# Reordering the start-up work on the Vector and SP queues: hand-fetched rows against preparation of the triangular top-layer weights

A Trainium2 kernel in raw Bass, reviewed for correctness before it was run.

## The reference

~~~python
import numpy as np
import jax
import jax.numpy as jnp
def _softmax(x, axis=-1):
    return jax.nn.softmax(x, axis=axis)
def _gelu(x):
    return jax.nn.gelu(x, approximate=True)
def _silu(x):
    return jax.nn.silu(x)
def _sigmoid(x):
    return jax.nn.sigmoid(x)
def _layernorm(x, axis=-1, eps=1e-05):
    m = jnp.mean(x, axis=axis, keepdims=True)
    v = jnp.var(x, axis=axis, keepdims=True)
    return (x - m) / jnp.sqrt(v + eps)
def _scatter_add(tgt, idx, src, axis=0):
    return tgt.at[idx].add(src)
def _segment_sum(src, seg, n):
    return jax.ops.segment_sum(src, seg, n)
kernel_name = 'mk_rec_standalone_d1_rec_r8_3bae86'
def setup_inputs(seed: int=0):
    np.random.seed(seed)
    _w = jnp.asarray
    def _rec_inputs():
        import jax
        import jax.numpy as jnp
        _rk = jax.random.key(seed)
        r_dense_features = -0.00338568 + 1.0005 * jax.random.normal(jax.random.fold_in(_rk, 1), (2048, 13), jnp.float32)
        r_sparse_features = jnp.stack([jax.random.randint(jax.random.fold_in(jax.random.fold_in(_rk, 2), 0), (2048,), 2, 12500, jnp.int32), jax.random.randint(jax.random.fold_in(jax.random.fold_in(_rk, 2), 1), (2048,), 1, 99999, jnp.int32), jax.random.randint(jax.random.fold_in(jax.random.fold_in(_rk, 2), 2), (2048,), 0, 12500, jnp.int32), jax.random.randint(jax.random.fold_in(jax.random.fold_in(_rk, 2), 3), (2048,), 5, 12500, jnp.int32), jax.random.randint(jax.random.fold_in(jax.random.fold_in(_rk, 2), 4), (2048,), 20, 99993, jnp.int32), jax.random.randint(jax.random.fold_in(jax.random.fold_in(_rk, 2), 5), (2048,), 0, 99993, jnp.int32), jax.random.randint(jax.random.fold_in(jax.random.fold_in(_rk, 2), 6), (2048,), 2, 99999, jnp.int32), jax.random.randint(jax.random.fold_in(jax.random.fold_in(_rk, 2), 7), (2048,), 2, 99995, jnp.int32), jax.random.randint(jax.random.fold_in(jax.random.fold_in(_rk, 2), 8), (2048,), 0, 99999, jnp.int32), jax.random.randint(jax.random.fold_in(jax.random.fold_in(_rk, 2), 9), (2048,), 2, 99986, jnp.int32), jax.random.randint(jax.random.fold_in(jax.random.fold_in(_rk, 2), 10), (2048,), 4, 99999, jnp.int32), jax.random.randint(jax.random.fold_in(jax.random.fold_in(_rk, 2), 11), (2048,), 15, 99999, jnp.int32), jax.random.randint(jax.random.fold_in(jax.random.fold_in(_rk, 2), 12), (2048,), 0, 99989, jnp.int32), jax.random.randint(jax.random.fold_in(jax.random.fold_in(_rk, 2), 13), (2048,), 5, 99990, jnp.int32), jax.random.randint(jax.random.fold_in(jax.random.fold_in(_rk, 2), 14), (2048,), 2, 99996, jnp.int32), jax.random.randint(jax.random.fold_in(jax.random.fold_in(_rk, 2), 15), (2048,), 3, 99994, jnp.int32), jax.random.randint(jax.random.fold_in(jax.random.fold_in(_rk, 2), 16), (2048,), 0, 99998, jnp.int32), jax.random.randint(jax.random.fold_in(jax.random.fold_in(_rk, 2), 17), (2048,), 13, 99998, jnp.int32), jax.random.randint(jax.random.fold_in(jax.random.fold_in(_rk, 2), 18), (2048,), 10, 12498, jnp.int32), jax.random.randint(jax.random.fold_in(jax.random.fold_in(_rk, 2), 19), (2048,), 0, 99999, jnp.int32), jax.random.randint(jax.random.fold_in(jax.random.fold_in(_rk, 2), 20), (2048,), 0, 99995, jnp.int32), jax.random.randint(jax.random.fold_in(jax.random.fold_in(_rk, 2), 21), (2048,), 1, 99998, jnp.int32), jax.random.randint(jax.random.fold_in(jax.random.fold_in(_rk, 2), 22), (2048,), 1, 99997, jnp.int32), jax.random.randint(jax.random.fold_in(jax.random.fold_in(_rk, 2), 23), (2048,), 2, 99989, jnp.int32), jax.random.randint(jax.random.fold_in(jax.random.fold_in(_rk, 2), 24), (2048,), 6, 12500, jnp.int32), jax.random.randint(jax.random.fold_in(jax.random.fold_in(_rk, 2), 25), (2048,), 2, 99995, jnp.int32)], axis=1)
        return (r_dense_features, r_sparse_features)
    r_dense_features, r_sparse_features = _rec_inputs()
    def _L0_rec_setup():
        import jax, jax.numpy as jnp
        import numpy as np
        B = 2048
        NUM_DENSE = 13
        NUM_SPARSE = 26
        VOCAB = 12500
        EMB = 64
        MLP_DIMS = [512, 256, 64]
        TOP_OUT = 256
        TRIU_I, TRIU_J = np.triu_indices(NUM_SPARSE, k=1)
        key = jax.random.key(seed)
        ks = jax.random.split(key, 12)
        inp = {}
        inp['dense_features'] = jax.random.normal(ks[0], (B, NUM_DENSE), dtype=jnp.float32)
        inp['sparse_features'] = jax.random.randint(ks[1], (B, NUM_SPARSE), 0, VOCAB, dtype=jnp.int64)
        inp['tables'] = jax.random.normal(ks[2], (NUM_SPARSE, VOCAB, EMB), dtype=jnp.float32) * 0.01
        dims = [NUM_DENSE] + MLP_DIMS
        for li in range(3):
            fan_in = dims[li]
            inp[f'W{li}'] = jax.random.normal(ks[3 + li], (dims[li], dims[li + 1]), dtype=jnp.float32) / np.sqrt(fan_in)
            inp[f'b{li}'] = jnp.zeros((dims[li + 1],), dtype=jnp.float32)
        top_in = MLP_DIMS[-1] + NUM_SPARSE * (NUM_SPARSE - 1) // 2
        inp['Wt'] = jax.random.normal(ks[6], (top_in, TOP_OUT), dtype=jnp.float32) / np.sqrt(top_in)
        inp['bt'] = jnp.zeros((TOP_OUT,), dtype=jnp.float32)
        return inp
    _L0_rec_all = _L0_rec_setup()
    _L0_rec_in = {k: v for k, v in _L0_rec_all.items() if k in ('tables', 'W0', 'b0', 'W1', 'b1', 'W2', 'b2', 'Wt', 'bt')}
    del _L0_rec_all
    return {'r_dense_features': r_dense_features, 'r_sparse_features': r_sparse_features, 'L0_rec_tables': _L0_rec_in['tables'], 'L0_rec_W0': _L0_rec_in['W0'], 'L0_rec_b0': _L0_rec_in['b0'], 'L0_rec_W1': _L0_rec_in['W1'], 'L0_rec_b1': _L0_rec_in['b1'], 'L0_rec_W2': _L0_rec_in['W2'], 'L0_rec_b2': _L0_rec_in['b2'], 'L0_rec_Wt': _L0_rec_in['Wt'], 'L0_rec_bt': _L0_rec_in['bt']}
def reference(r_dense_features, r_sparse_features, L0_rec_tables, L0_rec_W0, L0_rec_b0, L0_rec_W1, L0_rec_b1, L0_rec_W2, L0_rec_b2, L0_rec_Wt, L0_rec_bt):
    import jax
    import jax.numpy as jnp
    def _L0_rec_ref(dense_features, sparse_features, tables, W0, b0, W1, b1, W2, b2, Wt, bt):
        import jax, jax.numpy as jnp
        import numpy as np
        B = 2048
        NUM_DENSE = 13
        NUM_SPARSE = 26
        VOCAB = 12500
        EMB = 64
        MLP_DIMS = [512, 256, 64]
        TOP_OUT = 256
        TRIU_I, TRIU_J = np.triu_indices(NUM_SPARSE, k=1)
        x = jax.nn.relu(dense_features @ W0 + b0)
        x = jax.nn.relu(x @ W1 + b1)
        dense_out = jax.nn.relu(x @ W2 + b2)
        emb = jax.vmap(lambda t, idx: t[idx], in_axes=(0, 1), out_axes=1)(tables, sparse_features)
        gram = jnp.einsum('bid,bjd->bij', emb, emb)
        interact = gram[:, TRIU_I, TRIU_J]
        features = jnp.concatenate([dense_out, interact], axis=1)
        return features @ Wt + bt
    y = _L0_rec_ref(r_dense_features, r_sparse_features, L0_rec_tables, L0_rec_W0, L0_rec_b0, L0_rec_W1, L0_rec_b1, L0_rec_W2, L0_rec_b2, L0_rec_Wt, L0_rec_bt)
    return y
_drawn_inputs = setup_inputs
def setup_inputs(seed=0):
    import zlib
    import numpy as np
    out = dict(_drawn_inputs(seed))
    spreads = {'L0_rec_b0': (0.0, 0.1),
     'L0_rec_b1': (0.0, 0.1),
     'L0_rec_b2': (0.0, 0.1),
     'L0_rec_bt': (0.0, 0.1)}
    factors = {'L0_rec_tables': 8.0}
    for name, (base, spread) in spreads.items():
        noise = np.random.default_rng([zlib.crc32(name.encode()), seed]).standard_normal(out[name].shape)
        drawn = base * np.exp(spread * noise) if base else spread * noise
        out[name] = jnp.asarray(drawn.astype(out[name].dtype))
    for name, factor in factors.items():
        out[name] = (out[name] * factor).astype(out[name].dtype)
    return out
~~~

## The kernel before

This version passed the check below.

~~~python
import concourse.bass as bass
from concourse import mybir
from contextlib import ExitStack
def bass_dlrm_forward(
    nc: bass.Bass,
    dense: bass.AP,
    sparse: bass.AP,
    tables: bass.AP,
    w0: bass.AP,
    b0: bass.AP,
    w1: bass.AP,
    b1: bass.AP,
    w2: bass.AP,
    b2: bass.AP,
    wt: bass.AP,
    bt: bass.AP,
    out: bass.AP,
):
    fp32 = mybir.dt.float32
    i32 = mybir.dt.int32
    u32 = mybir.dt.uint32
    ALU = mybir.AluOpType
    ACT = mybir.ActivationFunctionType
    P = 128
    B, ND = dense.shape
    F = sparse.shape[1]
    VOCAB, EMB = tables.shape[1], tables.shape[2]
    H0, H1, H2 = w0.shape[1], w1.shape[1], w2.shape[1]
    NO = wt.shape[1]
    US = 64
    NU = B // US
    NP = NU // 2
    UR = 4
    ROUNDS = NU // UR
    RS = UR * US
    NK = F // 2
    FP = 32
    SQ = P // FP
    NG = US // SQ
    HG = NG // 2
    NS = F // SQ + 1
    CHUNKS = [range(0, 8), range(8, 12), range(12, NK)]
    LAST = len(CHUNKS) - 1
    BANK = [0, 1, 0]
    BY_HAND = [4, 7, 10, 14, 17, 20, 23, 27, 30]
    LOADED = 32
    ROW = EMB * 4
    def col(t, g):
        return SQ * t + g - 2
    def first_slot(g):
        return 0 if col(0, g) > 0 else 1
    sparse_v = sparse.rearrange("(h s t) f -> s h t f", h=2, t=NP)
    out_v = out.rearrange("(m t) o -> m t o", t=NP)
    dense_v = dense.rearrange("(m t) d -> m t d", t=NP)
    tables_v = tables.rearrange("f v e -> (f v) e")
    tables_bytes = tables.rearrange("f v e -> (f v e)").bitcast(mybir.dt.uint8)
    ctx = ExitStack()
    with ctx:
        def sb(name, shape, dt=fp32):
            return ctx.enter_context(nc.sbuf_tensor(name, shape, dt))
        def pb(name, shape, dt=fp32):
            return ctx.enter_context(nc.psum_tensor(name, shape, dt))
        def sem(name):
            return ctx.enter_context(nc.semaphore(name))
        ident = sb("ident", [P, P])
        raw_idx = sb("raw_idx", [P, 2, NP, F], i32)
        wrap = sb("wrap", [P, NU, NK])
        capped = sb("capped", [P, NU, NK])
        wrapped = sb("wrapped", [P, NU, NK])
        field_base = sb("field_base", [P, 1, NK], i32)
        by_hand = sb("by_hand", [P, len(BY_HAND), EMB])
        hand_raw = sb("hand_raw", [NU, US, 2], i32)
        hand_wrap = sb("hand_wrap", [NU, US, 2])
        hand_capped = sb("hand_capped", [NU, US, 2])
        hand_wrapped = sb("hand_wrapped", [NU, US, 2])
        hand_row = sb("hand_row", [NU, US, 2])
        hand_off = sb("hand_off", [NU, 2 * US], u32)
        row_idx = sb("row_idx", [P, NU, NK], u32)
        emb = sb("emb", [P, UR, NK, EMB])
        embT = sb("embT", [P, 2, US, FP])
        gram = sb("gram", [P, 2, NS, P])
        x_sb = sb("x_sb", [P, NP, ND])
        xT = sb("xT", [ND, NP, P])
        w0_sb = sb("w0_sb", [ND, H0])
        w1_sb = sb("w1_sb", [P, H0 // P, H1])
        w2_sb = sb("w2_sb", [P, H1 // P, H2])
        b0_sb = sb("b0_sb", [P, H0 // P])
        b1_sb = sb("b1_sb", [P, H1 // P])
        b2_sb = sb("b2_sb", [H2, 1])
        wd_sb = sb("wd_sb", [H2 + 1, NO])
        w_tri = sb("w_tri", [FP, F - 1, NO])
        w_gram = sb("w_gram", [P, NS, NO])
        h0 = sb("h0", [P, H0 // P, RS])
        h1 = sb("h1", [P, H1 // P, RS])
        h2 = sb("h2", [H2 + 1, RS])
        out_sb = sb("out_sb", [P, 2, NO])
        rowsT_ps = [pb(f"rowsT_ps_{i}", [P, 4, 2, US]) for i in range(2)]
        gram_ps = pb("gram_ps", [P, NG, P])
        mlp_ps = [pb(f"mlp_ps{i}", [P, 512]) for i in range(2)]
        zeros_set = sem("zeros_set")
        ident_ready = sem("ident_ready")
        base_ready = sem("base_ready")
        idx_in = [sem("idx_in_first"), sem("idx_in_rest")]
        idx_step = sem("idx_step")
        idx_ready = sem("idx_ready")
        later_ready = sem("later_ready")
        hand_idx_in = sem("hand_idx_in")
        hand_idx_step = sem("hand_idx_step")
        hand_idx_ready = sem("hand_idx_ready")
        by_hand_in = [sem(f"by_hand_in_{i}") for i in range(len(BY_HAND))]
        tri_zeroed = sem("tri_zeroed")
        consts_set = sem("consts_set")
        x_in = sem("x_in")
        xT_in_psum = sem("xT_in_psum")
        xT_ready = sem("xT_ready")
        mlp_w_in = sem("mlp_w_in")
        tri_in = sem("tri_in")
        w_top_in = sem("w_top_in")
        rows_in = [[sem(f"rows_in_{j}_{c}") for c in range(len(CHUNKS))] for j in range(UR)]
        rowsT_in_psum = [sem(f"rowsT_in_psum_{c}") for c in range(len(CHUNKS))]
        embT_even = [sem(f"embT_even_{c}") for c in range(len(CHUNKS))]
        embT_odd = [sem(f"embT_odd_{c}") for c in range(len(CHUNKS))]
        gram_in_psum = sem("gram_in_psum")
        gram_evac_dve = sem("gram_evac_dve")
        gram_evac_act = sem("gram_evac_act")
        l0_in_psum = sem("l0_in_psum")
        l1_in_psum = sem("l1_in_psum")
        l2_in_psum = sem("l2_in_psum")
        h0_ready = sem("h0_ready")
        h1_ready = sem("h1_ready")
        h2_ready = sem("h2_ready")
        top_in_psum = [sem(f"top_in_psum_{q}") for q in range(2)]
        out_ready = [sem(f"out_ready_{q}") for q in range(2)]
        stored = [sem(f"stored_{q}") for q in range(2)]
        PARTS = [(0, UR), (UR, NU)]
        def tri_row(i):
            return H2 + i * (F - 1) - i * (i - 1) // 2
        def rowsT_evac(copy, c, odd, j):
            ks = CHUNKS[c]
            m = len(ks[odd::2])
            dst = embT[0:EMB, j % 2, :, 0:F].rearrange("p s (k x) -> p k x s", x=2)
            return copy(dst[:, ks.start + odd:ks.stop:2],
                        rowsT_ps[BANK[c]][odd * EMB:(odd + 1) * EMB, 0:m])
        BLOCKS = [(s, g) for s in range(SQ) for g in range(SQ)]
        DVE_BLOCKS, ACT_BLOCKS = BLOCKS[:8], BLOCKS[8:]
        def gram_evac(copy, blocks, j, half):
            q, c0, a0, a1 = j // 2, (j % 2) * US, half * HG, (half + 1) * HG
            for s, g in blocks:
                t0 = first_slot(g)
                src = s * (F - 1) + col(t0, g) - 1
                last = copy(
                    gram[FP * g:FP * (g + 1), q, t0:NS, c0 + a0 * SQ + s:c0 + a1 * SQ:SQ],
                    gram_ps[FP * s:FP * (s + 1), a0:a1, src:src + SQ * (NS - t0 - 1) + 1:SQ].rearrange("p a t -> p t a"))
            return last
        def wait_if_any(eng, semaphore, count):
            if not isinstance(count, int) or count > 0:
                eng.wait_ge(semaphore, count)
        block = ctx.enter_context(nc.Block())
        @block.sync
        def _(sp):
            sp.dma_start(raw_idx[0:US, :, 0:UR // 2, :], sparse_v[:, :, 0:UR // 2, :]).then_inc(idx_in[0], 16)
            for x in range(2):
                sp.dma_start(raw_idx[x * US:(x + 1) * US, :, UR // 2:NP, :], sparse_v[:, :, UR // 2:NP, :]).then_inc(
                    idx_in[1], 16)
            for h in range(2):
                sp.dma_start(hand_raw[h * NP:(h + 1) * NP, :, :], sparse_v[:, h, :, F - 2:F].rearrange(
                    "s t x -> t s x")).then_inc(hand_idx_in, 16)
            sp.dma_start(w1_sb[:, :, :], w1.rearrange("(c p) n -> p c n", p=P)).then_inc(mlp_w_in, 16)
            sp.dma_start(w2_sb[:, :, :], w2.rearrange("(c p) n -> p c n", p=P)).then_inc(mlp_w_in, 16)
            sp.dma_start(wd_sb[0:H2, :], wt[0:H2, :]).then_inc(w_top_in, 16)
            sp.dma_start(wd_sb[H2:H2 + 1, :], bt.rearrange("(a n) -> a n", a=1)).then_inc(w_top_in, 16)
            sp.wait_ge(tri_zeroed, 1)
            for i in range(F - 1):
                n = F - 1 - i
                sp.dma_start(w_tri[i:i + 1, i:F - 1, :],
                             wt[tri_row(i):tri_row(i) + n, :].rearrange("(a j) n -> a j n", a=1)).then_inc(tri_in, 16)
            def fetch_rows(i, first, stop):
                n = BY_HAND[i]
                at = n % 2 * NP + n // 2
                for c0 in range(first, stop, LOADED):
                    _, offs = nc.values_load_multi_w_load_instructions(
                        hand_off[at:at + 1, c0:c0 + LOADED], engines=[sp.engine], min_val=0,
                        max_val=(F * VOCAB - 1) * ROW,
                        skip_runtime_bounds_check_because="DVE has clamped the rows to their tables")
                    for c, off in enumerate(offs, c0):
                        row = c % 2 * US + c // 2
                        sp.dma_start(by_hand[row:row + 1, i, :].bitcast(mybir.dt.uint8),
                                     tables_bytes[bass.ds(off, ROW)].rearrange("(a e) -> a e", a=1)
                                     ).then_inc(by_hand_in[i], 16)
            sp.wait_ge(hand_idx_ready, 1)
            fetch_rows(0, 0, 64)
            sp.wait_ge(tri_in, 16 * (F - 1))
            for g in range(SQ):
                t0 = first_slot(g)
                sp.dma_start(w_gram[FP * g:FP * (g + 1), t0:NS, :],
                             w_tri[:, col(t0, g) - 1:F - 1:SQ, :]).then_inc(w_top_in, 16)
            fetch_rows(0, 64, P)
            for i in range(1, len(BY_HAND)):
                fetch_rows(i, 0, P)
            for q in range(2):
                sp.wait_ge(stored[q], 16 * ROUNDS)
        @block.gpsimd
        def _(pool):
            for x in range(2):
                nc.gpsimd.iota(field_base[x * US:(x + 1) * US, 0, :], pattern=[[2 * VOCAB, NK]],
                               base=x * VOCAB, channel_multiplier=0).then_inc(base_ready, 1)
            pool.wait_ge(base_ready, 2)
            pool.wait_ge(zeros_set, 1)
            nc.gpsimd.affine_select(out=ident[:, :], in_=ident[:, :], pattern=[[-1, P]], base=0,
                                    channel_multiplier=1, compare_op=ALU.not_equal, fill=1.0).then_inc(ident_ready, 1)
            def gather(r, j):
                wait_if_any(pool, rowsT_in_psum[LAST], r * UR + j + 1 - UR)
                if r == 1 and j == 0:
                    pool.wait_ge(later_ready, 1)
                nc.gpsimd.nop(nofuse=True)
                for c, ks in enumerate(CHUNKS):
                    if c == LAST and r * UR + j in BY_HAND:
                        continue
                    for k in ks:
                        nc.gpsimd.indirect_dma_start(
                            emb[:, j, k, :], None, tables_v[:, :],
                            bass.IndirectOffsetOnAxis(ap=row_idx[:, r * UR + j, k:k + 1], axis=0),
                        ).then_inc(rows_in[j][c], 16)
            pool.wait_ge(idx_ready, 1)
            for r in range(ROUNDS):
                for j in range(UR):
                    gather(r, j)
        @block.vector
        def _(dve):
            nc.vector.memset(ident[:, :], 0.0).then_inc(zeros_set, 1)
            nc.vector.memset(w_gram[:, 0, :], 0.0)
            steps = [0]
            for part, (u0, u1) in enumerate(PARTS):
                if part == 1:
                    nc.vector.memset(w_tri[:, :, :], 0.0).then_inc(tri_zeroed, 1)
                dve.wait_ge(idx_in[part], 32)
                halves = [(slice(x * US, (x + 1) * US),
                           raw_idx[x * US:(x + 1) * US, :, u0 // 2:u1 // 2, x:F:2].rearrange("s h t k -> s t h k"))
                          for x in range(2)]
                def by_unit(buf, rows):
                    return buf[rows, u0:u1, :].rearrange("s (t h) k -> s t h k", h=2)
                for rows, raw in halves:
                    nc.vector.tensor_scalar(by_unit(wrap, rows), raw, 0.0, float(VOCAB), ALU.is_lt, ALU.mult)
                    last = nc.vector.tensor_scalar(by_unit(capped, rows), raw, float(VOCAB - 1), None, ALU.min)
                last.then_inc(idx_step, 1)
                dve.wait_ge(idx_step, 2 * part + 1)
                nc.vector.tensor_tensor(wrapped[:, u0:u1, :], capped[:, u0:u1, :], wrap[:, u0:u1, :],
                                        ALU.add).then_inc(idx_step, 1)
                dve.wait_ge(idx_step, 2 * part + 2)
                if part == 0:
                    dve.wait_ge(base_ready, 2)
                dst = row_idx[:, u0:u1, :]
                nc.vector.scalar_tensor_tensor(
                    out=dst, in0=wrapped[:, u0:u1, :], scalar=0.0,
                    in1=field_base[:, :, :].to_broadcast([P, u1 - u0, NK]), op0=ALU.max,
                    op1=ALU.add).then_inc(idx_ready if part == 0 else later_ready, 1)
            dve.wait_ge(hand_idx_in, 32)
            nc.vector.tensor_scalar(hand_wrap[:, :, :], hand_raw[:, :, :], 0.0, float(VOCAB), ALU.is_lt, ALU.mult)
            nc.vector.tensor_scalar(hand_capped[:, :, :], hand_raw[:, :, :], float(VOCAB - 1), None,
                                    ALU.min).then_inc(hand_idx_step, 1)
            dve.wait_ge(hand_idx_step, 1)
            nc.vector.tensor_tensor(hand_wrapped[:, :, :], hand_capped[:, :, :], hand_wrap[:, :, :],
                                    ALU.add).then_inc(hand_idx_step, 1)
            dve.wait_ge(hand_idx_step, 2)
            for x in range(2):
                last = nc.vector.tensor_scalar(hand_row[:, :, x], hand_wrapped[:, :, x], 0.0,
                                               float((F - 2 + x) * VOCAB), ALU.max, ALU.add)
            last.then_inc(hand_idx_step, 1)
            dve.wait_ge(hand_idx_step, 3)
            nc.vector.tensor_scalar(hand_off[:, :], hand_row[:, :, :].rearrange("n s x -> n (s x)"), float(ROW),
                                    None, ALU.mult).then_inc(hand_idx_ready, 1)
            nc.vector.memset(embT[:, :, :, :], 0.0)
            nc.vector.memset(gram[:, :, 0, :], 0.0)
            nc.vector.memset(h2[H2:H2 + 1, :], 1.0).then_inc(consts_set, 1)
            dve.wait_ge(consts_set, 1)
            def embT_evac(r, j):
                n = r * UR + j
                wait_if_any(dve, gram_in_psum, (n - 1) * 2)
                for c in range(len(CHUNKS)):
                    dve.wait_ge(rowsT_in_psum[c], n + 1)
                    rowsT_evac(nc.vector.tensor_copy, c, 0, j).then_inc(embT_even[c], 1)
            def gram_blocks(r, j):
                if j % 2 == 0:
                    wait_if_any(dve, top_in_psum[j // 2], r)
                for half in range(2):
                    dve.wait_ge(gram_in_psum, (r * UR + j) * 2 + half + 1)
                    gram_evac(nc.vector.tensor_copy, DVE_BLOCKS, j, half).then_inc(gram_evac_dve, 1)
            def out_evac(r, q):
                dve.wait_ge(top_in_psum[q], r + 1)
                wait_if_any(dve, stored[q], r * 16)
                nc.vector.tensor_copy(out_sb[:, q, :], mlp_ps[q][:, 0:NO]).then_inc(out_ready[q], 1)
            def vector_round(r, first=False):
                for j in range(UR):
                    embT_evac(r, j)
                    if j == 0 and not first:
                        out_evac(r - 1, 1)
                    if j == 3:
                        out_evac(r, 0)
                    gram_blocks(r, j)
            vector_round(0, first=True)
            for r in range(1, ROUNDS):
                vector_round(r)
            out_evac(ROUNDS - 1, 1)
        @block.scalar
        def _(act):
            act.dma_start(raw_idx[US:P, :, 0:UR // 2, :], sparse_v[:, :, 0:UR // 2, :]).then_inc(idx_in[0], 16)
            act.dma_start(x_sb[:, :, :], dense_v).then_inc(x_in, 16)
            act.dma_start(w0_sb[:, :], w0).then_inc(mlp_w_in, 16)
            with nc.allow_non_contiguous_dma(reason="bias columns"):
                act.dma_start(b0_sb[:, :], b0.rearrange("(c p) -> p c", p=P)).then_inc(mlp_w_in, 16)
                act.dma_start(b1_sb[:, :], b1.rearrange("(c p) -> p c", p=P)).then_inc(mlp_w_in, 16)
                act.dma_start(b2_sb[:, :], b2.rearrange("(p c) -> p c", c=1)).then_inc(mlp_w_in, 16)
            for i in range(4):
                act.wait_ge(xT_in_psum, i + 1)
                nc.scalar.copy(xT[:, 4 * i:4 * i + 4, :], rowsT_ps[i % 2][0:ND, :, :, :]).then_inc(xT_ready, 1)
            act.wait_ge(consts_set, 1)
            act.wait_ge(mlp_w_in, 96)
            def embT_evac(r, j):
                n = r * UR + j
                wait_if_any(act, gram_in_psum, (n - 1) * 2)
                for c in range(len(CHUNKS)):
                    if len(CHUNKS[c]) > 1:
                        act.wait_ge(rowsT_in_psum[c], n + 1)
                        rowsT_evac(nc.scalar.copy, c, 1, j).then_inc(embT_odd[c], 1)
            def gram_blocks(r, j):
                if j % 2 == 0:
                    wait_if_any(act, top_in_psum[j // 2], r)
                for half in range(2):
                    act.wait_ge(gram_in_psum, (r * UR + j) * 2 + half + 1)
                    gram_evac(nc.scalar.copy, ACT_BLOCKS, j, half).then_inc(gram_evac_act, 1)
            def l0_evac(r):
                for half in range(2):
                    act.wait_ge(l0_in_psum, r * 2 + half + 1)
                    for m in range(2):
                        c = 2 * half + m
                        last = nc.scalar.activation(h0[:, c, :], mlp_ps[half][:, m * RS:(m + 1) * RS], ACT.Relu,
                                                    bias=b0_sb[:, c:c + 1])
                last.then_inc(h0_ready, 1)
            def l1_evac(r):
                act.wait_ge(l1_in_psum, r + 1)
                for m in range(2):
                    last = nc.scalar.activation(h1[:, m, :], mlp_ps[0][:, m * RS:(m + 1) * RS], ACT.Relu,
                                                bias=b1_sb[:, m:m + 1])
                last.then_inc(h1_ready, 1)
            def l2_evac(r):
                act.wait_ge(l2_in_psum, r + 1)
                nc.scalar.activation(h2[0:H2, :], mlp_ps[1][0:H2, 0:RS], ACT.Relu,
                                     bias=b2_sb[:, 0:1]).then_inc(h2_ready, 1)
            def store(r, q):
                act.wait_ge(out_ready[q], r + 1)
                act.dma_start(out_v[:, bass.ds(r * 2 + q, 1), :], out_sb[:, q:q + 1, :]).then_inc(stored[q], 16)
            def scalar_round(r, first=False):
                embT_evac(r, 0)
                if not first:
                    store(r - 1, 0)
                gram_blocks(r, 0)
                embT_evac(r, 1)
                if not first:
                    store(r - 1, 1)
                l0_evac(r)
                gram_blocks(r, 1)
                l1_evac(r)
                embT_evac(r, 2)
                l2_evac(r)
                gram_blocks(r, 2)
                embT_evac(r, 3)
                gram_blocks(r, 3)
            scalar_round(0, first=True)
            for r in range(1, ROUNDS):
                scalar_round(r)
            store(ROUNDS - 1, 0)
            store(ROUNDS - 1, 1)
        @block.tensor
        def _(pe):
            pe.wait_ge(ident_ready, 1)
            pe.wait_ge(x_in, 16)
            for t in range(NP):
                i, u = t // 4, t % 4
                if u == 0 and i >= 2:
                    pe.wait_ge(xT_ready, i - 1)
                last = nc.tensor.transpose(rowsT_ps[i % 2][0:ND, u, :, :], x_sb[:, t, :], ident[:, :])
                if u == 3:
                    last.then_inc(xT_in_psum, 1)
            pe.wait_ge(xT_ready, 4)
            pe.wait_ge(mlp_w_in, 96)
            pe.wait_ge(consts_set, 1)
            def mlp_l0(r):
                for half in range(2):
                    wait_if_any(pe, out_ready[half], r)
                    nc.tensor.nop(nofuse=True)
                    for m in range(2):
                        c = 2 * half + m
                        last = nc.tensor.matmul(mlp_ps[half][:, m * RS:(m + 1) * RS], w0_sb[:, c * P:(c + 1) * P],
                                                xT[:, bass.ds(r * 2, 2), :], start=True, stop=True)
                    last.then_inc(l0_in_psum, 1)
            def mlp_l1(r):
                pe.wait_ge(h0_ready, r + 1)
                for m in range(2):
                    for c in range(H0 // P):
                        last = nc.tensor.matmul(mlp_ps[0][:, m * RS:(m + 1) * RS], w1_sb[:, c, m * P:(m + 1) * P],
                                                h0[:, c, :], start=(c == 0), stop=(c == H0 // P - 1))
                last.then_inc(l1_in_psum, 1)
            def mlp_l2(r):
                pe.wait_ge(h1_ready, r + 1)
                for c in range(H1 // P):
                    last = nc.tensor.matmul(mlp_ps[1][0:H2, 0:RS], w2_sb[:, c, :], h1[:, c, :],
                                            start=(c == 0), stop=(c == H1 // P - 1))
                last.then_inc(l2_in_psum, 1)
            def transposes(r, j, chunks=range(len(CHUNKS))):
                n = r * UR + j
                for c in chunks:
                    ks = CHUNKS[c]
                    own = c == LAST and n in BY_HAND
                    if own:
                        pe.wait_ge(by_hand_in[BY_HAND.index(n)], 16 * P)
                    else:
                        earlier = sum(m in BY_HAND for m in range(j, n, UR)) if c == LAST else 0
                        pe.wait_ge(rows_in[j][c], (r + 1 - earlier) * (16 * len(ks)))
                    if c == LAST:
                        pe.wait_ge(embT_even[0], n + 1)
                        pe.wait_ge(embT_odd[0], n + 1)
                    else:
                        wait_if_any(pe, embT_even[c], n)
                        wait_if_any(pe, embT_odd[c], n)
                        if c == 0:
                            wait_if_any(pe, embT_even[LAST], n)
                    if len(ks) == 1:
                        nc.tensor.nop(nofuse=True)
                    for k in ks[::2]:
                        m = min(2, ks.stop - k)
                        last = nc.tensor.transpose(rowsT_ps[BANK[c]][0:m * EMB, (k - ks.start) // 2, :, :],
                                                   by_hand[:, BY_HAND.index(n), :] if own else emb[:, j, k:k + m, :],
                                                   ident[:, :])
                    last.then_inc(rowsT_in_psum[c], 1)
            def gram_products(r, j):
                n = r * UR + j
                pe.wait_ge(embT_even[LAST], n + 1)
                pe.wait_ge(embT_odd[LAST - 1], n + 1)
                for half in range(2):
                    wait_if_any(pe, gram_evac_dve, (n - 1) * 2 + half + 1)
                    wait_if_any(pe, gram_evac_act, (n - 1) * 2 + half + 1)
                    for a in range(half * HG, (half + 1) * HG):
                        samples = embT[:, j % 2, a * SQ:(a + 1) * SQ, :]
                        last = nc.tensor.matmul(gram_ps[:, a, 0:SQ * (F - 1)], samples.rearrange("p s f -> p (s f)"),
                                                samples[:, :, 1:F], start=True, stop=True)
                    last.then_inc(gram_in_psum, 1)
            def top(r, q, slots=range(NS)):
                if slots.start == 0:
                    pe.wait_ge(h2_ready, r + 1)
                    nc.tensor.matmul(mlp_ps[q][:, 0:NO], h2[:, q * P:(q + 1) * P], wd_sb[:, :],
                                     start=True, stop=False)
                    pe.wait_ge(gram_evac_dve, (r * UR + 2 * q + 2) * 2)
                    pe.wait_ge(gram_evac_act, (r * UR + 2 * q + 2) * 2)
                for t in slots:
                    last = nc.tensor.matmul(mlp_ps[q][:, 0:NO], gram[:, q, t, :], w_gram[:, t, :],
                                            start=False, stop=(t == NS - 1))
                if slots.stop == NS:
                    last.then_inc(top_in_psum[q], 1)
            def tensor_round(r, first=False):
                transposes(r, 0)
                if not first:
                    top(r - 1, 1)
                gram_products(r, 0)
                transposes(r, 1)
                mlp_l0(r)
                gram_products(r, 1)
                mlp_l1(r)
                transposes(r, 2)
                mlp_l2(r)
                gram_products(r, 2)
                if first:
                    pe.wait_ge(w_top_in, 96)
                    pe.wait_ge(tri_zeroed, 1)
                if r == ROUNDS - 1:
                    top(r, 0)
                    transposes(r, 3)
                else:
                    transposes(r, 3, range(1))
                    top(r, 0, range(0, 3))
                    transposes(r, 3, range(1, 2))
                    top(r, 0, range(3, NS))
                    transposes(r, 3, range(2, 3))
                gram_products(r, 3)
            tensor_round(0, first=True)
            for r in range(1, ROUNDS):
                tensor_round(r)
            top(ROUNDS - 1, 1)
_INS = ['r_dense_features', 'r_sparse_features', 'L0_rec_tables', 'L0_rec_W0', 'L0_rec_b0', 'L0_rec_W1',
        'L0_rec_b1', 'L0_rec_W2', 'L0_rec_b2', 'L0_rec_Wt', 'L0_rec_bt']
_OUTS = [((2048, 256), 'float32')]
def kernel(**inputs):
    import numpy as _np
    import concourse.bacc as _bacc
    from concourse import mybir as _mybir
    from concourse.bass_utils import run_bass_kernel_spmd as _run
    nc = _bacc.Bacc("TRN2", target_bir_lowering=False, num_devices=1)
    arrays, args = {}, []
    for name in _INS:
        a = _np.ascontiguousarray(inputs[name])
        arrays[f"in_{name}_dram"] = a
        args.append(nc.dram_tensor(f"in_{name}_dram", a.shape, _mybir.dt.from_np(a.dtype), kind="ExternalInput").ap())
    for i, (shape, dtype) in enumerate(_OUTS):
        dt = _mybir.dt.from_np(_np.dtype(dtype))
        args.append(nc.dram_tensor(f"out_{i}_dram", shape, dt, kind="ExternalOutput").ap())
    bass_dlrm_forward(nc, *args)
    r = _run(nc, [arrays], core_ids=[0])
    got = tuple(r.results[0][f"out_{i}_dram"] for i in range(len(_OUTS)))
    return got[0]
~~~

## The change

The kernel fetches the last two embedding fields of nine units through SP register-addressed DMAs, to relieve the gather queue. This version brings the first of those fetches forward. The Vector engine computes the row offsets before it zeroes `w_tri`, and SP issues the first 64 hand-fetched rows before it loads the 25 weight rows into `w_tri`. The top-layer weights are not needed until the first `top` call of round 0, so their preparation can come later at start-up.

~~~diff
--- before.py
+++ after.py
@@ -168,13 +168,8 @@
             sp.dma_start(w1_sb[:, :, :], w1.rearrange("(c p) n -> p c n", p=P)).then_inc(mlp_w_in, 16)
             sp.dma_start(w2_sb[:, :, :], w2.rearrange("(c p) n -> p c n", p=P)).then_inc(mlp_w_in, 16)
             sp.dma_start(wd_sb[0:H2, :], wt[0:H2, :]).then_inc(w_top_in, 16)
             sp.dma_start(wd_sb[H2:H2 + 1, :], bt.rearrange("(a n) -> a n", a=1)).then_inc(w_top_in, 16)
-            sp.wait_ge(tri_zeroed, 1)
-            for i in range(F - 1):
-                n = F - 1 - i
-                sp.dma_start(w_tri[i:i + 1, i:F - 1, :],
-                             wt[tri_row(i):tri_row(i) + n, :].rearrange("(a j) n -> a j n", a=1)).then_inc(tri_in, 16)
             def fetch_rows(i, first, stop):
                 n = BY_HAND[i]
                 at = n % 2 * NP + n // 2
                 for c0 in range(first, stop, LOADED):
@@ -188,8 +183,13 @@
                                      tables_bytes[bass.ds(off, ROW)].rearrange("(a e) -> a e", a=1)
                                      ).then_inc(by_hand_in[i], 16)
             sp.wait_ge(hand_idx_ready, 1)
             fetch_rows(0, 0, 64)
+            sp.wait_ge(tri_zeroed, 1)
+            for i in range(F - 1):
+                n = F - 1 - i
+                sp.dma_start(w_tri[i:i + 1, i:F - 1, :],
+                             wt[tri_row(i):tri_row(i) + n, :].rearrange("(a j) n -> a j n", a=1)).then_inc(tri_in, 16)
             sp.wait_ge(tri_in, 16 * (F - 1))
             for g in range(SQ):
                 t0 = first_slot(g)
                 sp.dma_start(w_gram[FP * g:FP * (g + 1), t0:NS, :],
@@ -230,10 +230,8 @@
             nc.vector.memset(ident[:, :], 0.0).then_inc(zeros_set, 1)
             nc.vector.memset(w_gram[:, 0, :], 0.0)
             steps = [0]
             for part, (u0, u1) in enumerate(PARTS):
-                if part == 1:
-                    nc.vector.memset(w_tri[:, :, :], 0.0).then_inc(tri_zeroed, 1)
                 dve.wait_ge(idx_in[part], 32)
                 halves = [(slice(x * US, (x + 1) * US),
                            raw_idx[x * US:(x + 1) * US, :, u0 // 2:u1 // 2, x:F:2].rearrange("s h t k -> s t h k"))
                           for x in range(2)]
@@ -271,8 +269,9 @@
                                     None, ALU.mult).then_inc(hand_idx_ready, 1)
             nc.vector.memset(embT[:, :, :, :], 0.0)
             nc.vector.memset(gram[:, :, 0, :], 0.0)
             nc.vector.memset(h2[H2:H2 + 1, :], 1.0).then_inc(consts_set, 1)
+            nc.vector.memset(w_tri[:, :, :], 0.0).then_inc(tri_zeroed, 1)
             dve.wait_ge(consts_set, 1)
             def embT_evac(r, j):
                 n = r * UR + j
                 wait_if_any(dve, gram_in_psum, (n - 1) * 2)
~~~

## The check

The check is the build for the chip, then a run in the instruction-level simulator with its race detector on. The run must end, and the outputs must be finite and agree with the reference within bounds. The ways it can end:

A. it passes
B. a data race: two accesses to the same memory (SBUF, PSUM or DRAM) that nothing orders, a PSUM bank conflict among them
C. a semaphore race: a wait that different increments can meet, or an increment or clear that is not ordered with a wait and can change what the wait sees
D. deadlock or hang: instructions wait on each other for ever, whether the build finds the cycle, the simulator stops, or the run times out
E. NaN or inf turns up in an output or on the way
F. wrong values: finite, but they differ from the reference by more than the check allows
G. a read of memory that was never written or still holds another tile's data, or an access out of bounds
H. the build refuses the kernel: no space, an operand or instruction that the hardware rules do not allow, or a check of the builder such as low-precision accumulation
I. the chip stops the program with an error

## The review, before the run

The change moves two things. The Vector `memset(w_tri)` with its `tri_zeroed` increment now follows the `consts_set` increment. SP's `wait_ge(tri_zeroed, 1)` and the 25 `w_tri` loads now follow `fetch_rows(0, 0, 64)`.

**Deadlock.** This is the first risk, because SP and Vector now wait on each other in a new order.
- SP reaches `wait_ge(hand_idx_ready, 1)` after issuing the `raw_idx`, `hand_raw`, `w1`, `w2`, `wt` and `bt` loads, with no wait before it.
- Before `hand_idx_ready`, Vector needs `idx_in[0]` = 32 (one SP and one ACT load), `idx_in[1]` = 32 (two SP loads), `base_ready` = 2 from Pool, and `hand_idx_in` = 32 (two SP loads). All of these are issued ahead of any blocking wait. Pool's iotas precede its own waits.
- After `hand_idx_ready`, Vector runs three memsets and then the `w_tri` memset, with no wait between them. So `tri_zeroed` always reaches 1, including while SP is still inside `fetch_rows(0, 0, 64)`.
- PE's `wait_ge(w_top_in, 96)` depends on SP, and SP does not wait on PE before the final `stored` waits. There is no cycle.

**w_tri.** The writers are the Vector memset and 25 SP loads; the readers are the four SP copies into `w_gram`. Memset to loads is ordered by `sp.wait_ge(tri_zeroed, 1)`, which moved together with the loads. Loads to copies is ordered by `sp.wait_ge(tri_in, 16 * (F - 1))`, which is 400 for 25 loads of 16. No other engine touches `w_tri`, and no SBUF storage is reused within the ExitStack.

**w_gram.** `memset(w_gram[:, 0, :])` is still the second Vector instruction, and the later `tri_zeroed` increment still follows it on the same queue. SP's copies, one of which overwrites slot 0, come after that wait. PE still executes `wait_ge(w_top_in, 96)` and `wait_ge(tri_zeroed, 1)` before its first `top`. The 96 is two `wd_sb` loads plus four copies, 6 × 16.

**consts_set.** Its increment stays on the `h2` memset, behind the `embT` and `gram` memsets. The new `w_tri` memset lies between that increment and `dve.wait_ge(consts_set, 1)`. That wait need not cover `w_tri`, since Vector never reads or rewrites it. ACT and PE see the same meaning of `consts_set` as before.

**The removed memset in part 1.** Nothing depended on its position. Part 0 writes units 0–3 of `wrap`, `capped`, `wrapped` and `row_idx`, and part 1 writes units 4–31. The `idx_step` counts stay 1, 2, 3, 4.

**Hand-fetched rows.** `hand_off` is read by SP only after `hand_idx_ready`. The calls keep their order: 64 rows of unit 4, then the other 64, then the eight remaining units. Each `by_hand_in[i]` still gets 128 × 16 = 2048, which is what PE waits for. PE first needs this at unit 4, in round 1. The moved DMAs use static addresses, so they add no register pressure between the 32-register loads.

**PSUM.** No access changes. `rowsT_ps` bank reuse stays guarded by `embT_even` and `embT_odd`. Vector and ACT still read different quadrants: `DVE_BLOCKS` on partitions 0–63, `ACT_BLOCKS` on 64–127. Vector's first `embT_evac` stood behind this memset of 25 × 256 = 6400 elements per partition before as well, so Vector reaches it later by at most that one memset. Every consumer is semaphore-gated, so that is delay only.

**Build and numerics.** No shape, dtype, buffer or semaphore was added, and the arithmetic is identical. `w_tri` is zeroed in full before its lower triangle is copied, so no unwritten bytes reach `w_gram`.

The place that deserves the least trust is `tri_zeroed`, because one increment also stands for the `w_gram` slot 0 memset. It closes through Vector queue order, exactly as it did before.

Chances: A 95%, B 1.5%, C 0.5%, D 1%, E 0.3%, F 0.5%, G 0.5%, H 0.5%, I 0.2%.

Forecast: A.

## The result

The version passed the check. It also gave the right result on a Trainium2 chip.

## An earlier try

An earlier version of this change read memory that it had not written, or went out of bounds:

~~~text
RuntimeError: Attempt to read data for sbuf tensor embT (id: 21) accessed memory that's partially uninitialized
~~~

From that version to this one:

~~~diff
--- before.py
+++ after.py
@@ -267,7 +267,7 @@
             dve.wait_ge(hand_idx_step, 3)
             nc.vector.tensor_scalar(hand_off[:, :], hand_row[:, :, :].rearrange("n s x -> n (s x)"), float(ROW),
                                     None, ALU.mult).then_inc(hand_idx_ready, 1)
-            nc.vector.memset(embT[:, :, :, F:FP], 0.0)
+            nc.vector.memset(embT[:, :, :, :], 0.0)
             nc.vector.memset(gram[:, :, 0, :], 0.0)
             nc.vector.memset(h2[H2:H2 + 1, :], 1.0).then_inc(consts_set, 1)
             nc.vector.memset(w_tri[:, :, :], 0.0).then_inc(tri_zeroed, 1)
~~~

## Which parts matter

Each of these was run through the same check:

- the change without its part at lines 172 to 176 (from `sp.wait_ge(tri_zeroed, 1)`) of the kernel before: failed with a data race ("RaceCondition: Single-core race (core 0) / WRITE(w_tri) without proper synchronization with prior op WRITE(w_tri) that updates tri_in to 16, but this WRITE only waited on tri_in >= 0. Both are SDMA packets (numbered per (queue, engine) ring, over the whole run, in the order their producers registered them): prior is packets on HWDGE queue of SP (qSPDynamicHW) engines 0 (#9 on engine 0); current is packets on HWDGE queue of SP (qSPDynamicHW) engines 0 (#98 on engine 0): same ring (engine 0), but no packet from #9 up to (not including) #98 carries DMB or W")
- the change without its part at lines 192 to 192 (from `sp.wait_ge(tri_in, 16 * (F - 1))`) of the kernel before: deadlocked ("DeadlockException: Deadlock detected! / simulate(): machine quiescent with 29 timeline(s) still parked — deadlock: /   core 0 I-257: parked on SemWait { wait: SyncWait { sync_type: semaphore, id: 126, ant_name: Some("tri_in"), wait_mode: sem_ge_imm, wait_value: Some(400), wait_reg: None }, receive_overhead_ns: 0 }")
- the change without its part at lines 234 to 235 (from `if part == 1:`) of the kernel before: failed with a data race ("RaceCondition: Single-core race (core 0) / WRITE(w_tri) without proper synchronization with prior op WRITE(w_tri) which is DVE instruction #25, but this WRITE is only synchronized with DVE instructions through #21. The current op is SDMA packets on HWDGE queue of SP (qSPDynamicHW) engines 0 (#73 on engine 0). / Prior Instruction I-4916 : DVE Memset out=[dt.float32@w_tri_set:[[6400, 32], [1, 6400]]] mode=Const constant=0  update:S[tri_zeroed]++1")

## Why

The change moves two kinds of writes to `w_tri` later, the memset and the 25 loads, each in its own engine's program order. Every wait still has its full count and every byte of `w_tri` keeps a single order of writers.

**Memset against loads on `w_tri`.** The memset now stands after the `consts_set` increment on the Vector queue. The 25 loads stand after `sp.wait_ge(tri_zeroed, 1)`, which moved with them. This works because `tri_zeroed` has exactly one producer.

The run that kept the old memset under `if part == 1:` shows the slip. The first memset already raised `tri_zeroed` to 1, so the wait said nothing about the second. The tool names the prior write as "DVE instruction #25", with SP synchronized only "through #21". Counting Vector's compute instructions in that variant, without waits, gives 21 for the `hand_off` write that raises `hand_idx_ready`. It gives 25 for the second `w_tri` memset, and the two numbers agree with the message. SP's packet #73 fits the first `w_tri` load: nine SP loads (#0 to #8), then 64 fetched rows.

**Loads against loads.** Each row of `w_tri` must be loaded once. With the old block left in place as well, both batches pass the same `tri_zeroed` wait. Nothing between them waits on `tri_in`, and the tool reports a race between packets #9 and #98. The gap of 89 is 25 loads plus 64 fetched rows, so these fit the same first row loaded twice. Both were on one SP ring, and that did not order them.

**Loads against copies.** `sp.wait_ge(tri_in, 16 * (F - 1))` asks for 400, which is 25 × 16. It needs every load complete, so sharing one semaphore among the 25 is safe here.

The run without the inserted block fits the code, in which these loads are the only source. On SP the waiter stands after `fetch_rows(0, 0, 64)` and before the `w_gram` copies. The instructions that should release it are absent, and the tool shows a wait on `tri_in` for 400 parked. By the code, PE would also stop at `w_top_in` 96, because the four copies lie behind SP's wait.

**No cycle.** SP now reaches `sp.wait_ge(hand_idx_ready, 1)` with only unblocked loads ahead of it. Vector needs nothing that SP issues after that wait before it raises `tri_zeroed`. The passing run confirms this.

**`embT`.** The earlier try narrowed the memset to `embT[:, :, :, F:FP]` and failed on a read of partially uninitialized `embT`. The reason is in the code: `rowsT_evac` writes `embT[0:EMB, ...]`, partitions 0 to 63, while `gram_products` reads `embT[:, j % 2, ...]` on all 128. Columns 0 to 25 of partitions 64 to 127 get their only write from the memset. This version zeroes the whole tensor again, as the kernel before did.

**Not settled.** Leaving out the new Vector memset alone was not run; by the code SP would park at `tri_zeroed`. Dropping only the moved `tri_zeroed` wait was not run either. No timing is shown, so whether the earlier fetch helps is open.

## On a chip

The version gave the right result on a Trainium2 chip, so what stays open is timing on other runs: one right answer does not show that every interleaving is safe. That the full 400 on `tri_in` means all the loads have landed rests on the Trainium skill, "DMA: Bandwidth & Descriptors", by which only a DMA's full increment of 16 means that its data is there. That `tri_zeroed` also covers the memset of `w_gram` slot 0 rests on Vector queue order in the code; no separate chip test of it is shown.

## The review in hindsight

The forecast of A was right. Two steps decided it: listing everything Vector needs before `hand_idx_ready` and noting that no wait stands from there to `tri_zeroed`, which ruled out a cycle between SP and Vector, and following `w_tri` from memset through loads to copies with the count of 400.

The left-out-part runs bear on the second of those steps. Two of them break the order of writes on `w_tri`, and one starves the 400. The review's figure of 25 × 256 = 6400 elements per partition also matches the memset in the tool text.

It did not say in so many words that `tri_zeroed` has a single producer and that each `w_tri` row is loaded once, though both follow from its account. Its place of least trust, the `w_gram` slot 0 memset covered by `tri_zeroed`, was not what any shown run broke.

The full `embT` memset, on which the earlier try failed, is an unchanged line beside the change. The review names it only as standing ahead of the `consts_set` increment, and nothing in the diff under review called its extent into question.

## What to carry to other kernels

When an initialization and the loads that overwrite it are moved, check that each old copy is gone and each new copy is present. In the runs shown, a leftover memset with its increment satisfied a wait for 1 too early, a leftover load raced with its twin even on the same ring, and missing loads starved the wait that counts them. When a memset is narrowed, compare what the other writers cover with what the reader takes, in partitions as well as columns. As the Trainium skill, "DMA: Bandwidth & Descriptors", states, sharing a queue does not order two DMAs; its cure, where the second depends on the first, is that the issuing engine waits on the first one's full semaphore count before it issues the second. Where DMAs in flight share a semaphore, check that the count cannot be met by another one's increments.
